# A change to a kernel

A Trainium2 kernel in raw Bass. Each change is traced through the code before it is run; then its result is given, and at the end why.

## The inputs

From the reference program:

~~~python
kernel_name = 'mk_adaln_d1_jaxref_r8_43ea11'
~~~

The reference program's inputs, by name, type and shape:

~~~text
L0_attn_x: float32 [4, 512, 256]
L0_attn_wq: float32 [256, 256]
L0_attn_wk: float32 [256, 64]
L0_attn_wv: float32 [256, 64]
L0_attn_wo: float32 [256, 256]
L0_ffn_gate_w: float32 [16, 256]
L0_ffn_expert_up_w: float32 [16, 352, 256]
L0_ffn_expert_down_w: float32 [16, 256, 176]
L0_ffn_shared_up_w: float32 [704, 256]
L0_ffn_shared_down_w: float32 [256, 352]
L0_c: float32 [4, 256]
L0_wmod: float32 [256, 1536]
~~~

## The kernel

This version passes the check below. Parts that the changes do not touch are left out, as marked.

~~~python
from contextlib import ExitStack
import numpy as np
import concourse.bass as bass
from concourse import mybir
P = 128
ALU = mybir.AluOpType
ACT = mybir.ActivationFunctionType
AX = mybir.AxisListType
F32 = mybir.dt.float32
I32 = mybir.dt.int32
U32 = mybir.dt.uint32
BF16 = mybir.dt.bfloat16
B, T, D = 4, 512, 256
NH, NKV, HD = 32, 8, 8
REP = NH // NKV
DC = D // P
QT = T // P
NT = B * QT
GH = NKV // 2
HH = NH // 2
E, I = 16, 176
G, TOPG, TOPK = 4, 2, 4
I1 = I - P
SCHUNKS = (P, P, 2 * I - 2 * P)
PARTS = 3
VW = HD + 1
TP = T + 64
PR = PARTS * PARTS * HD
KR = PR + PARTS
ROW_KEYS = 3
MR = KR + -(-(P - 1) // ROW_KEYS)
COPIED = 48
MASK_Q = (-2.0 ** 93, -2.0 ** 46, -0.5)
MASK_K = (2.0 ** -62, 2.0 ** -15, 2.0 ** 32)
EPS = 1e-5
NEG = -1e30
REGION = B * T + P
TILES = B * T * TOPK // P + E - 1
XT, YO = 8, 4
I2 = I // 2
ROW = D + 1 + E
DUMMY = E * REGION
ARENA = 40609
SCALE = float(HD) ** -0.5
SA, CA, GA, SB, CB, GB = (DC * n for n in range(6))
HALVES = 2 * B
GROUPS = [(q, kt) for q in range(QT) for kt in (q, *range(q))]
NG = len(GROUPS)
E_TOT = NG * GH
FIRST = {q: GROUPS.index((q, q)) for q in range(QT)}
S_HEADS = {0: 4, 1: 2, 2: 1, 3: 1}
S_PAIRS = {q: HH // (2 * S_HEADS[q]) for q in range(QT)}
S_BASE = {q: sum(S_PAIRS[k] for k in range(q)) for q in range(QT)}
S_TOT = sum(S_PAIRS.values())
WEIGH = {n: (1, n + 8) if n < 2 else (0, n - 2) for n in range(NG)}
LEAVE = {1: (1, 3), 2: (0, 0), 4: (0, 1), 7: (0, 2)}
SLOTS = 4
QBUF = 3
IDLE = 14
def adaln_block(nc, x, wq, wk, wv, wo, gate_t, up_t, down_t, shared_up_t, shared_down_t, c_t, wmod, out):
    q_rows = nc.dram_tensor("q_rows", (B, 2, KR, HH, TP), BF16, kind="Internal").ap()
    k_rows = nc.dram_tensor("k_rows", (B, 2, PARTS, PARTS, HD, GH * T), BF16, kind="Internal").ap()
    mod_rows = nc.dram_tensor("mod_rows", (B, 4 * D), F32, kind="Internal").ap()
    x_rows = nc.dram_tensor("x_rows", (DUMMY + P, ROW), F32, kind="Internal").ap()
    y_sum = [nc.dram_tensor(f"y_sum{i}", (B * T + P, D), F32, kind="Internal").ap() for i in range(2)]
    y_values = nc.dram_tensor("y_values", (2, GH, REP, HD, T), F32, kind="Internal").ap()
    y_totals = nc.dram_tensor("y_totals", (2, GH * REP, T), F32, kind="Internal").ap()
    y_inverse = nc.dram_tensor("y_inverse", (2, GH * REP, T), F32, kind="Internal").ap()
    with ExitStack() as ctx:
        def sb(name, shape, dt=F32):
            return ctx.enter_context(nc.sbuf_tensor(name, shape, dt))
        def sem(name):
            return ctx.enter_context(nc.semaphore(name))
        bank = ctx.enter_context(nc.psum_tensor("bank", [P, 8, 512], F32))
        ident = sb("ident", [P, P])
        earlier = sb("earlier", [P, E, E], BF16)
        before_bf = sb("before_bf", [P, P], BF16)
        ones_bf = sb("ones_bf", [P, P], BF16)
        counts = sb("counts", [P, 3 * E + 2 * TILES + 1])
        eps = sb("eps", [P, 1])
        warm = sb("warm", [P, 1])
        X = sb("X", [P, NT, D])
        gate_bc = sb("gate_bc", [P, B, 4, D])
        mod = sb("mod", [P, 2 * DC, B])
        wo_sb = sb("wo_sb", [P, 2, D])
        ln_st = sb("ln_st", [P, QT, 6])
        ln_mv = sb("ln_mv", [P, QT, 2])
        ln_sd = sb("ln_sd", [P, QT])
        ln_rs = sb("ln_rs", [P, QT])
        arena = sb("arena", [P, ARENA])
        def region(start):
            place = [start]
            def take(*dims, dt=F32):
                n = int(np.prod(dims))
                words = n // 2 if dt == BF16 else n
                piece = arena[:, place[0]:place[0] + words]
                place[0] += words
                assert place[0] <= arena.shape[1]
                if dt != F32:
                    piece = piece.bitcast(dt)
                names = "abcd"[:len(dims)]
                return piece.rearrange(f"p ({' '.join(names)}) -> p {' '.join(names)}", **dict(zip(names, dims)))
            return take
        take = region(0)
        probs = take(SLOTS, GH, T)
        Q = [take(HH, T, dt=BF16) for i in range(QBUF)]
        K = [take(GH, T, dt=BF16) for i in (2, 0, 1)]
        K = [K[1], K[2], K[0]]
        take = region(23552)
        ws_up = take(DC, 4 * I)
        ws_down = take(3, D)
        fill = take(ROW)
        rows = take(NT, ROW)
        V_AT, O_AT = 30369, 34465
        take = region(V_AT)
        V = take(NT, NKV, VW)
        nm_rows = [take(P)[0:HH] for q in range(QT)]
        nm_parts = [take(PARTS, P, dt=BF16)[0:HH] for q in range(QT)]
        take = region(O_AT)
        O = [take(REP, T) for s in range(2)]
        Yp = [take(T) for k in range(2)]
        Y = [take(T) for s in range(2)]
        prod = Yp[0].rearrange("p (i d) -> p i d", i=2)
        negm = [sb(f"negm{s}", [P, QT, HH]) for s in range(2)]
        nm_res = sb("nm_res", [HH, P])
        take = region(0)
        wmod_sb = take(DC, 6 * D)
        mask_q, mask_k = (take(P, dt=BF16) for i in range(2))
        zero_bf = take(T, dt=BF16)
        parts = [region(at_)(3, PARTS, T, dt=BF16) for at_ in (16384, 23552)]
        take = region(26001)
        hT = [take(DC, T) for i in range(2)]
        res = take(3, T)
        wq_sb = take(DC, D)
        wk_sb = take(DC, NKV * HD)
        wv_sb = take(DC, NKV * HD)
        c_sb = take(DC, B)
        sc_sb = take(DC, B)
        take = region(O_AT)
        xn = [take(QT, D) for i in range(2)]
        row_mod = take(4, D)
        row_abs = take(2, D)
        row_sgn = take(2, D)
        counts_i = take(3 * E + 2 * TILES + 1).bitcast(I32)
        take = region(0)
        y_back = take(B, 2, QT, D)
        take = region(0)
        w_up = take(E, DC, 2 * I)
        w_down = [take(E, D) for c in range(2)]
        h2T = [take(DC, T) for b in range(B)]
        h2T = [h2T[1], h2T[2], h2T[0], h2T[3]]
        take = region(V_AT)
        cmp = [take(TILES + 1, E, dt=BF16) for i in range(2)]
        sg = [take(T) for k in range(3)]
        y_shared = take(2, 2, D)
        aT = [region(O_AT + i * REP * T)(3, T) for i in range(2)]
        tail = region(O_AT)
        xt = [tail(ROW) for i in range(XT)]
        xT = [tail(DC, P) for i in range(2)]
        act_g = [tail(I) for i in range(2)]
        actT = [tail(2, P) for i in range(2)]
        yo = [tail(D) for i in range(YO)]
        gate_sb = sb("gate_sb", [P, DC, E])
        norm_st = sb("norm_st", [P, NT, 6])
        norm_mv = sb("norm_mv", [P, NT, 2])
        norm_sd = sb("norm_sd", [P, NT])
        norm_rs = sb("norm_rs", [P, NT])
        rt = sb("rt", [P, 8, QT, E])
        sel_bf = sb("sel_bf", [P, QT, E], BF16)
        taken = sb("taken", [P, E])
        slot_f = sb("slot_f", [P, QT, TOPK])
        minus_half = sb("minus_half", [P, QT])
        slots = sb("slots", [P, NT, TOPK], U32)
        few = sb("few", [P, 8, E])
        big = sb("big", [P, QT, TOPK, E])
        tab = big[0:1].rearrange("p a b c -> p (a b c)")[:, 0:3 * TILES].rearrange("p (a t) -> p a t", a=3)
        totals = sb("totals", [P, 64])[:, :]
        inverse = sb("inverse", [P, 64])[:, :]
        best = sb("best", [P, QT, 8])
        chosen = sb("chosen", [P, QT, 8], U32)
        more = [sb(f"more{i}", [P, QT, G, G], BF16) for i in range(2)]
        pad_row = sb("pad_row", [1, E], I32)
        tile_row = sb("tile_row", [1, TILES], I32)
        tile_expert = sb("tile_expert", [1, TILES], I32)
        names = """norm2 y_mm added norm_st norm_mv centred inverse_sd spread2 rows_turned turned w_in wm_in wg_in c_in wo_in
            const_done silu_c mod_done mod_used gate_mm gate_rows gate_out gate_bc v_ones mask_q mask_k mask_rows mask_in0 mask_in1 mask_in2 zero_out ln_stats ln_sdev xn_ready
            tr_done h_ready qkv_done qkv_high v_done res1 res_out mid_done low_done low_first first_out warmed counted
            s_ready s_free st_ready st_free av_done o_free misc_ready misc_free nm_split y_ready x2_ready
            lg_done soft exp_l route chain pchain inverted p_ready numbered gate_in ws_up_in wu_in wd_in wd_zero
            ws_in filled sh_up sh_silu sh_a sh_down ys_ready ys_out0 ys_out1 y_zero subtracted sel_ready
            pos_done pos_used routed run_done table rows_out pad_out cleared tx_done xT_ready up_done silu_done
            a_ready ta_done aT_ready dn_done yo_ready extra scat0 scat1 fin out_done""".split()
        s = {n: sem(n) for n in names}
# ... lines 194 to 204 left out
        def link(eng, ins):
            chained[0] += 1
            ins.then_inc(s["chain"], 1)
            eng.wait_ge(s["chain"], chained[0])
        def above(eng, signal, count):
            if count > 0:
                eng.wait_ge(signal, count)
        def layer_norm(dve, b, to):
# ... lines 213 to 223 left out
            for i in range(QT):
                last = nc.vector.tensor_scalar(to(i), X[:, b * QT + i, :], ln_mv[:, i, 0:1], ln_rs[:, i:i + 1],
                                               ALU.subtract, ALU.mult)
            last.then_inc(s["xn_ready"], 1)
        MISC, OBANK = 7, 6
# ... lines 229 to 241 left out
        def score_bank(u, tile):
            return 4 + tile % 2 if u < HALVES - 1 else (4, 5, 0, 1)[(tile - E_TOT * u) % 4]
        NORM_AT = {(0, 0): ("stats", 0), (1, 0): ("stats", 1), (2, 0): ("stats", 2), (2, 2): ("stats", 3),
                   (3, 0): ("mean", 0),
                   (6, 0): ("centre", 0), (7, 0): ("centre", 1), (7, 2): ("centre", 2), (8, 0): ("centre", 3)}
        SCALE_AT = {(0, 0): 0, (1, 0): 1, (2, 0): 2, (2, 2): 3}
        def pairs_after(q, slot):
            n = (q + 1) * GH
            return range(slot * S_PAIRS[q] // n, (slot + 1) * S_PAIRS[q] // n)
        def norm_stats(dve, m, i):
            if i == 0:
                dve.wait_ge(*((s["x2_ready"], 2 * m + 2) if m < B - 1 else (s["added"], 4)))
            t = m * QT + i
            nc.vector.bn_stats(norm_st[:, t, :], X[:, t, :]).then_inc(s["norm_st"], 1)
        def norm_mean(dve, m):
            dve.wait_ge(s["norm_st"], QT * m + QT)
            for t in range(m * QT, m * QT + QT):
                last = nc.vector.bn_aggr(norm_mv[:, t, :], norm_st[:, t, :])
            last.then_inc(s["norm_mv"], 1)
        def centre(dve, m, i):
            if i == 0:
                dve.wait_ge(s["norm_mv"], m + 1)
            t = m * QT + i
            nc.vector.scalar_tensor_tensor(out=rows[:, t, 0:D], in0=X[:, t, :], scalar=norm_mv[:, t, 0:1],
                                           in1=gate_bc[:, m, 3, :], op0=ALU.subtract,
                                           op1=ALU.mult).then_inc(s["centred"], 1)
        def scale_rows(dve, m, i):
            if i == 0:
                dve.wait_ge(s["inverse_sd"], m + 1)
                dve.wait_ge(s["centred"], QT * m + QT)
            t = m * QT + i
            nc.vector.scalar_tensor_tensor(out=rows[:, t, 0:D], in0=rows[:, t, 0:D], scalar=norm_rs[:, t:t + 1],
                                           in1=gate_bc[:, m, 2, :], op0=ALU.mult, op1=ALU.add).then_inc(s["norm2"], 1)
        def first_bank(u, pair):
            return (6 if u == 0 else 2) * (pair % 2)
        def max_place(u, q):
            return bank[0:HH, 5, 2 * P:3 * P] if u == 0 and q < QT - 1 else bank[0:HH, MISC, 0:P]
        def products_of(b):
            return 4 + 3 * b
        def parts_of(b):
            return 3 + 2 * b
        def residues_of(b):
            return 3 + b
        PLACE = {}
# ... lines 286 to 294 left out
        with nc.Block() as block:
            @block.sync
            def _(sp):
                def load_x(b):
                    sp.dma_start(X[:, b * QT:b * QT + QT, :], x[b].rearrange("(t p) d -> p t d", p=P)).then_inc(x_in[b], 16)
                def store_keys(b, h, signal):
                    for j in range(PARTS):
                        sp.dma_start(k_rows[b, h, :, j, :, :].rearrange("n d (g t) -> (d g) n t", g=GH),
                                     parts[b % 2][32 * h:32 * h + 32, 2, :, :]).then_inc(signal, 16)
                def store_side(b, h, signal):
                    for n in range(PARTS):
                        sp.dma_start(q_rows[b, h, n * PR // PARTS:(n + 1) * PR // PARTS].rearrange(
                                         "(j d) m t -> (d m) j t", j=PARTS)[:, :, 0:T],
                                     parts[b % 2][:, h, :, :]).then_inc(signal, 16)
                def store_parts(b):
                    sp.wait_ge(s["low_done"], b)
                    for h in range(2):
                        store_keys(b, h, q_out[b])
                        store_side(b, h, q_out[b])
                def load_half(u):
                    b, h, i = u // 2, u % 2, u % QBUF
                    sp.dma_start(Q[i][0:KR, :, :], q_rows[b, h, :, :, 0:T]).then_inc(q_in[i], 16)
                    sp.dma_start(K[i][0:PR, :, :].rearrange("p g t -> p (g t)"),
                                 k_rows[b, h].rearrange("n j d m -> (n j d) m")).then_inc(k_in[i], 16)
# ... lines 319 to 328 left out
                def put_negm(u, q):
                    n = QT * u + q
                    sp.wait_ge(s["nm_split"], 4 * n + 4)
                    for j in range(PARTS):
                        sp.dma_start(Q[u % QBUF][PR + j:PR + j + 1, :, q * P:q * P + P],
                                     nm_parts[q][:, j, :]).then_inc(nm_in[q], 16)
# ... lines 335 to 351 left out
                def spread_inverse(u):
                    h = u % 2
                    sp.wait_ge(s["inverted"], u + 1)
                    sp.dma_start(y_inverse[h].rearrange("n (a t) -> (n a) t", a=P // (GH * REP)), inverse
                                 ).then_inc(i_out[h], 16)
                    sp.wait_ge(i_out[h], 16 * (u // 2 + 1))
                    sp.dma_start(Yp[1][:, :], y_inverse[h].unsqueeze(1).to_broadcast([GH * REP, HD, T])).then_inc(y_in[h], 16)
# ... lines 359 to 451 left out
                def load(t):
                    row = sp.value_load(tile_row[0:1, t:t + 1], min_val=0, max_val=DUMMY)
                    sp.dma_start(xt[t % XT], x_rows[bass.ds(row, P), :]).then_inc(xt_in[t % XT], 16)
# ... lines 455 to 473 left out
            def _(pe):
# ... lines 475 to 481 left out
                def parts_left(b):
                    if b > 0:
                        pe.wait_ge(*((s["res1"], residues_of(b - 1)) if b < 3 else (s["res_out"], b - 2)))
# ... lines 485 to 508 left out
                def project_in(b):
                    project_k(b)
                    project_q(b, 0)
                    project_q(b, 1)
                    project_v(b)
# ... lines 514 to 589 left out
                def half(u):
                    for n, (q, kt) in enumerate(GROUPS):
                        for g in range(GH):
                            slot = GH * (n - FIRST[q]) + g
                            scores(u, n, g)
                            if g == 0:
                                back_, m = WEIGH[n]
                                if u - back_ >= 0:
                                    weigh_values(u - back_, m)
                            if u + 1 < HALVES:
                                for i in pairs_after(q, slot):
                                    scores_for_max(u + 1, q, i)
                            if (n, g) == (0, 2):
                                turn_max(u, QT - 1)
                            elif kt == q and g == 2 and u + 1 < HALVES:
                                turn_max(u + 1, q - 1)
                            if u % 2 == 0 and u > 0 and (n, g) in ((9, 1), (9, 3)):
                                project(u // 2 - 1, g // 2)
                            if u == HALVES - 1:
                                if (n, g) == (0, 3):
                                    turn_rows2(0)
                                if (n, g) == (1, 3):
                                    logits(0)
                                if (n, g) == (2, 1):
                                    turn_rows2(1)
                                if (n, g) == (5, 1):
                                    positions(0)
                                if (n, g) == (6, 1):
                                    logits(1)
                                if (n, g) == (8, 1):
                                    turn_rows2(2)
                def turn_rows2(m):
# ... lines 622 to 628 left out
                    for c in range(DC):
                        k = 2 + c if m < B - 1 else 7 - c
                        for i in range(QT):
                            last = nc.tensor.transpose(bank[:, k, i * P:i * P + P],
                                                       rows[:, m * QT + i, c * P:c * P + P], ident[:, :])
                    last.then_inc(s["rows_turned"], 1)
                def logits(m):
# ... lines 636 to 793 left out
                def expert_of(t):
                    return pe.value_load(tile_expert[0:1, t:t + 1], min_val=0, max_val=E - 1)
# ... lines 796 to 838 left out
                def deviation(b):
                    act.wait_ge(s["ln_stats"], b + 1)
                    nc.scalar.activation(ln_sd[:, :], ln_mv[:, :, 1], ACT.Sqrt,
                                         bias=eps[:, :]).then_inc(s["ln_sdev"], 1)
# ... lines 843 to 859 left out
                def high_sides(b, h0, h1):
                    act.wait_ge(s["qkv_done"], products_of(b - 1) + 2 if b else 2 + h0)
                    nc.scalar.activation(parts[b % 2][:, h0:h1, 0, :], bank[:, 2 + h0:2 + h1, :],
                                         ACT.Copy).then_inc(s["qkv_high"], 1)
                def mid_keys(b):
                    act.wait_ge(s["res1"], residues_of(b) if b else 1)
                    nc.scalar.activation(parts[b % 2][0:64, 2, 1, :], res[0:64, 2, :], ACT.Copy).then_inc(s["mid_done"], 1)
                def mid_sides(b, h0, h1):
                    act.wait_ge(s["res1"], residues_of(b) if b else 2 + h0)
                    nc.scalar.activation(parts[b % 2][:, h0:h1, 1, :], res[:, h0:h1, :], ACT.Copy).then_inc(s["mid_done"], 1)
# ... lines 870 to 876 left out
                def out_whole(b):
                    act.wait_ge(s["low_done"], b - 1)
                    nc.scalar.activation(res[0:64, 2, :], bank[0:64, 4, :], ACT.Copy)
                    nc.scalar.activation(res[:, 0:2, :], bank[:, 2:4, :], ACT.Copy).then_inc(s["res_out"], 1)
# ... lines 881 to 925 left out
                def exponential(m):
                    act.wait_ge(*((s["misc_free"], misc_use["logits", m] + 1) if m < B - 1 else (s["subtracted"], 1)))
                    nc.scalar.activation(rt[:, 0], rt[:, 0], ACT.Exp).then_inc(s["exp_l"], 1)
                def half(u):
                    for n, (q, kt) in enumerate(GROUPS):
                        group = NG * u + n
                        above(act, s["av_done"], group - SLOTS + 1)
                        for g in range(GH):
                            tile = E_TOT * u + GH * n + g
                            act.wait_ge(s["st_ready"], tile + 1)
                            nc.scalar.activation(probs[:, group % SLOTS, g, :], bank[:, score_bank(u, tile), :], ACT.Exp,
                                                 scale=SCALE).then_inc(s["st_free"], 1)
                            if g == 1 and n in LEAVE:
                                back_, left = LEAVE[n]
                                if u - back_ >= 0:
                                    out_of_psum(u - back_, left)
                            if u == HALVES - 1 and (n, g) in ((2, 1), (7, 2)):
                                exponential(n // 7)
# ... lines 944 to 947 left out
                def last_turned():
                    act.wait_ge(s["rows_turned"], B)
                    for c in range(DC):
                        last = nc.scalar.activation(h2T[B - 1][:, c, :], bank[:, 7 - c, :], ACT.Copy)
                    last.then_inc(s["turned"], 1)
                def last_deviation():
                    act.wait_ge(s["norm_mv"], B)
                    nc.scalar.activation(norm_sd[:, (B - 1) * QT:], norm_mv[:, (B - 1) * QT:, 1], ACT.Sqrt,
                                         bias=eps[:, :]).then_inc(s["spread2"], 1)
# ... lines 957 to 992 left out
                def rows_out_of_psum(t):
                    act.wait_ge(s["tx_done"], t + 1)
                    above(act, s["up_done"], t - 1)
                    nc.scalar.activation(xT[t % 2].rearrange("p c n -> p (c n)"), bank[:, t % 2, 0:DC * P],
                                         ACT.Copy).then_inc(s["xT_ready"], 1)
                def silu(t):
                    act.wait_ge(s["up_done"], t + 1)
                    above(act, s["ta_done"], t - 1)
                    nc.scalar.activation(act_g[t % 2], bank[:, 2 + t % 2, 0:I], ACT.Silu).then_inc(s["silu_done"], 1)
                def act_out_of_psum(t):
                    act.wait_ge(s["ta_done"], t + 1)
                    above(act, s["dn_done"], t - 1)
                    nc.scalar.activation(actT[t % 2][0:I2].rearrange("p c n -> p (c n)"), bank[0:I2, 4 + t % 2, 0:2 * P],
                                         ACT.Copy).then_inc(s["aT_ready"], 1)
# ... lines 1007 to 1018 left out
            def _(gp):
                n = [0]
                def step(ins):
                    n[0] += 1
                    ins.then_inc(s["pchain"], 1)
                    gp.wait_ge(s["pchain"], n[0])
                def low(b):
                    mid, low_ = parts[b % 2][:, :, 1, :], parts[b % 2][:, :, 2, :]
                    gp.wait_ge(s["mid_done"], parts_of(b))
                    nc.gpsimd.tensor_tensor(low_[:, 0:2], res[:, 0:2, :], mid[:, 0:2], ALU.subtract)
                    nc.gpsimd.tensor_tensor(low_[0:64, 2], res[0:64, 2, :], mid[0:64, 2],
                                            ALU.subtract).then_inc(s["low_done"], 1)
# ... lines 1031 to 1037 left out
                def mask(u, n, g):
                    block_ = probs[:, (NG * u + n) % SLOTS, g, :].rearrange("p (r t) -> p r t", r=REP)
                    gp.wait_ge(s["st_free"], E_TOT * u + GH * n + g + 1)
                    nc.gpsimd.affine_select(out=block_, in_=block_, compare_op=ALU.is_ge, fill=0.0, base=0,
                                            pattern=[[0, REP], [1, P]], channel_multiplier=-1).then_inc(s["p_ready"], 1)
# ... lines 1043 to 1061 left out
                    nc.gpsimd.tensor_tensor(norm_rs[:, m * QT:m * QT + QT], sd, minus_half[:, :],
                                            ALU.pow).then_inc(s["inverse_sd"], 1)
                step(nc.gpsimd.memset(ident[:, :], 0.0))
                nc.gpsimd.affine_select(out=ident[:, :], in_=ident[:, :], compare_op=ALU.not_equal, fill=1.0,
                                        base=0, pattern=[[-1, P]], channel_multiplier=1).then_inc(s["const_done"], 1)
                gp.wait_ge(s["const_done"], 1)
                def masked(to, signal, count, **how):
                    nc.gpsimd.affine_select(out=to[:, :], in_=to[:, :], **how).then_inc(s[signal], 1)
                    gp.wait_ge(s[signal], count)
                past = 1 - ROW_KEYS * KR
                nc.gpsimd.memset(mask_q[:, :], MASK_Q[0]).then_inc(s["mask_q"], 1)
                gp.wait_ge(s["mask_q"], 1)
                for i in range(2):
                    masked(mask_q, "mask_q", 2 + i, compare_op=ALU.not_equal, fill=MASK_Q[1 + i], base=-past - i,
                           pattern=[[1, P]], channel_multiplier=-ROW_KEYS)
                masked(mask_q, "mask_q", 4, compare_op=ALU.is_ge, fill=0.0, base=past + 1, pattern=[[-1, P]],
                       channel_multiplier=ROW_KEYS)
                top = P // 2
                nc.gpsimd.tensor_copy(Q[0][top:P, 0:2, :].rearrange("p m (t n) -> p (m t) n", n=P),
                                      mask_q[top:P, :].unsqueeze(1).to_broadcast([top, 2 * QT, P])
                                      ).then_inc(s["mask_rows"], 1)
                gp.wait_ge(s["mask_rows"], 1)
                nc.gpsimd.memset(mask_k[:, :], 0.0).then_inc(s["mask_k"], 1)
                gp.wait_ge(s["mask_k"], 1)
                for i in range(ROW_KEYS):
                    masked(mask_k, "mask_k", 2 + i, compare_op=ALU.not_equal, fill=MASK_K[i], base=-past - i,
                           pattern=[[1, P]], channel_multiplier=-ROW_KEYS)
                masked(mask_k, "mask_k", 5, compare_op=ALU.is_ge, fill=1.0, base=-KR, pattern=[[0, P]],
                       channel_multiplier=1)
                nc.gpsimd.memset(zero_bf, 0.0).then_inc(s["mask_k"], 1)
                gp.wait_ge(s["mask_k"], 6)
                nc.gpsimd.tensor_copy(K[0][top:P, :, :].rearrange("p g (t n) -> p (g t) n", n=P),
                                      mask_k[top:P, :].unsqueeze(1).to_broadcast([top, GH * QT, P])
                                      ).then_inc(s["mask_rows"], 1)
                gp.wait_ge(s["mask_rows"], 2)
                step(nc.gpsimd.memset(minus_half[:, :], -0.5))
                step(nc.gpsimd.memset(before_bf[:, :], 1.0))
                step(nc.gpsimd.memset(ones_bf[:, :], 1.0))
                step(nc.gpsimd.memset(earlier[:, :, :], 1.0))
                step(nc.gpsimd.affine_select(out=before_bf[:, :], in_=before_bf[:, :], compare_op=ALU.is_gt,
                                             fill=0.0, base=0, pattern=[[1, P]], channel_multiplier=-1))
                step(nc.gpsimd.affine_select(out=earlier[:, :, :], in_=earlier[:, :, :], compare_op=ALU.is_gt,
                                             fill=0.0, base=0, pattern=[[1, E], [-1, E]], channel_multiplier=0))
                at_ = 0
                for step_, num, cm in ((REGION, E, 0), (P, E, 0), (P, NT, 1), (1, TILES, 0),
                                       (P, TILES, 0), (0, 1, 1)):
                    step(nc.gpsimd.iota(counts_i[:, at_:at_ + num], [[step_, num]], 0, cm))
                    at_ += num
                nc.gpsimd.tensor_copy(counts[:, :], counts_i[:, :]).then_inc(s["counted"], 1)
                low(1)
                residue(2)
                split(0, 0)
                low(2)
                split(0, 1)
                residue(3)
                split(0, 2)
                for u in range(HALVES):
                    for q in range(QT):
                        for g in range(GH):
                            mask(u, FIRST[q], g)
                            if g == 2 and q == 0:
                                split(u, QT - 1)
                            elif g == 2 and u + 1 < HALVES:
                                split(u + 1, q - 1)
                        if (u, q) == (0, 0):
                            low(3)
                        if u in (3, 5) and q == 2:
                            inverse_deviation(u // 2 - 1)
                        if u == HALVES - 1 and q == 1:
                            inverse_deviation(B - 2)
                    if u == 1:
                        gp.wait_ge(s["counted"], 1)
                        gp.wait_ge(q_out[B - 1], 64 * PARTS)
                        nc.gpsimd.memset(fill[:, :], 0.0).then_inc(s["numbered"], 1)
                        gp.wait_ge(s["numbered"], 1)
                        nc.gpsimd.tensor_scalar(fill[:, D:D + 1].bitcast(U32), PLACE["partition"], float(B * T), None,
                                                ALU.add).then_inc(s["filled"], 1)
                        nc.gpsimd.tensor_copy(rows[:, :, D].bitcast(U32), PLACE["token"]).then_inc(s["numbered"], 1)
                        nc.gpsimd.tensor_copy(taken[:, :], PLACE["first"]).then_inc(s["numbered"], 1)
                gp.wait_ge(s["numbered"], 3)
                for m in range(B):
                    gp.wait_ge(s["routed"], m + 1)
                    for i in range(QT):
                        for k in range(TOPK):
                            t = m * QT + i
                            gp.indirect_dma_start(x_rows, bass.IndirectOffsetOnAxis(ap=slots[:, t, k:k + 1], axis=0),
                                                  rows[:, t, :], None).then_inc(s["rows_out"], 16)
                def add_rows(t):
                    gp.wait_ge(s["yo_ready"], t + 1)
                    above(gp, scat[t % 2], 16 * (t // 2))
                    gp.indirect_dma_start(y_sum[t % 2],
                                          bass.IndirectOffsetOnAxis(ap=xt[t % XT][:, D:D + 1].bitcast(U32), axis=0),
                                          yo[t % YO], None, compute_op=ALU.add).then_inc(scat[t % 2], 16)
                gp.wait_ge(s["y_zero"], 32)
                for h in range(2):
                    gp.wait_ge(ys_out[h], 16 * B)
                for t in range(TILES):
                    add_rows(t)
            @block.vector
            def _(dve):
                def norm(b):
                    dve.wait_ge(x_in[b], 16)
                    layer_norm(dve, b, lambda i: xn[b % 2][:, i, :])
                def residue(b):
                    dve.wait_ge(s["qkv_high"], parts_of(b))
                    dve.wait_ge(s["low_first"], 3)
                    mine = parts[b % 2]
                    nc.vector.tensor_tensor(res[:, 0:2, :], bank[:, 2:4, :], mine[:, 0:2, 0, :], ALU.subtract)
                    nc.vector.tensor_tensor(res[0:64, 2, :], bank[0:64, 4, :], mine[0:64, 2, 0, :],
                                            ALU.subtract).then_inc(s["res1"], 1)
                def first(piece):
                    return (0, 64, 2, 4) if piece == 0 else (0, P, piece - 1, piece + 1)
                def first_residue(piece):
                    a, z, c, k = first(piece)
                    dve.wait_ge(s["qkv_high"], piece + 1)
                    nc.vector.tensor_tensor(res[a:z, c, :], bank[a:z, k, :], parts[0][a:z, c, 0, :],
                                            ALU.subtract).then_inc(s["res1"], 1)
                def first_low(piece):
                    a, z, c, k = first(piece)
                    dve.wait_ge(s["mid_done"], piece + 1)
                    dve.wait_ge(s["res1"], piece + 1)
                    nc.vector.tensor_tensor(parts[0][a:z, c, 2, :], res[a:z, c, :], parts[0][a:z, c, 1, :],
                                            ALU.subtract).then_inc(s["low_first"], 1)
                def gate_rows():
                    dve.wait_ge(s["gate_mm"], 1)
                    gates = (bank[0:B, 6, 0:D], bank[0:B, 7, D:2 * D])
                    for k, g_ps in enumerate(gates):
                        nc.vector.tensor_scalar(row_sgn[0:B, k, :], g_ps, 0.0, 2.0, ALU.is_ge, ALU.mult)
                        last = nc.vector.tensor_scalar(row_abs[0:B, k, :], g_ps, -1.0, 0.25, ALU.mult, ALU.max)
                    link(dve, last)
                    for k, g_ps in enumerate(gates):
                        last = nc.vector.tensor_tensor(row_abs[0:B, k, :], g_ps, row_abs[0:B, k, :], ALU.max)
                    nc.vector.tensor_copy(row_mod[0:B, 2, :], bank[0:B, 6, D:2 * D])
                    link(dve, nc.vector.tensor_scalar(row_mod[0:B, 3, :], bank[0:B, 7, 0:D], 1.0, None, ALU.add))
                    nc.vector.scalar_tensor_tensor(out=row_mod[0:B, 0:2, :], in0=row_sgn[0:B], scalar=-1.0,
                                                   in1=row_abs[0:B], op0=ALU.add,
                                                   op1=ALU.mult).then_inc(s["gate_rows"], 1)
                def maxima(u, q, i):
                    heads, n = S_HEADS[q], (q + 1) * P
                    pair = S_TOT * u + S_BASE[q] + i
                    buf = first_bank(u, pair)
                    dve.wait_ge(s["s_ready"], pair + 1)
                    view = bank[:, buf:buf + 2, 0:heads * n].rearrange("p j (i n) -> p j i n", i=heads)
                    to = negm[u % 2][:, q, 2 * i * heads:2 * i * heads + 2 * heads].rearrange("p (j i) -> p j i", j=2)
                    nc.vector.tensor_reduce(to, view, AX.X, ALU.max, negate=True).then_inc(s["s_free"], 1)
                def take_max(u, q):
                    k = QT * u + q
                    dve.wait_ge(s["misc_ready"], misc_use["turn", u, q] + 1)
                    above(dve, s["nm_split"], 4 * (k - QT + 1))
                    nc.vector.tensor_copy(nm_rows[q][:, :], max_place(u, q)).then_inc(s["misc_free"], 1)
                def invert(u):
                    dve.wait_ge(t_in[u % 2], 16 * (u // 2 + 1))
                    nc.vector.reciprocal(inverse, totals).then_inc(s["inverted"], 1)
                def normalise(u):
                    dve.wait_ge(y_in[u % 2], 32 * (u // 2 + 1))
                    nc.vector.tensor_tensor(Y[u % 2][:, :], Yp[0][:, :], Yp[1][:, :], ALU.mult).then_inc(s["y_ready"], 1)
                def residual(b, w):
                    use = misc_use["project", b, w]
                    if (b, w) == (0, 0):
# ... lines 1221 to 1225 left out
                    nc.vector.tensor_tensor(prod[:, :, :], bank[:, MISC, :].rearrange("p (i d) -> p i d", i=2), g1,
                                            ALU.mult).then_inc(s["misc_free"], 1)
                    dve.wait_ge(s["misc_free"], use + 1)
                    nc.vector.tensor_tensor(x_, x_, prod[:, :, :], ALU.add).then_inc(s["x2_ready"], 1)
                def half(u):
                    for n, (q, kt) in enumerate(GROUPS):
                        for g in range(GH):
                            slot = GH * (n - FIRST[q]) + g
                            if u + 1 < HALVES:
                                for i in pairs_after(q, slot):
                                    maxima(u + 1, q, i)
                            if (n, g) == (0, 2):
                                take_max(u, QT - 1)
                            elif kt == q and g == 2 and u + 1 < HALVES:
                                take_max(u + 1, q - 1)
                            if u > 0 and (n, g) == (5, 2):
                                invert(u - 1)
                            if u > 0 and (n, g) == (8, 2):
                                normalise(u - 1)
                            if u % 2 == 0 and u > 0 and (n, g) in ((9, 1), (9, 3)):
                                residual(u // 2 - 1, g // 2)
                            if u in (3, 5) and (n, g) in NORM_AT:
                                what, i = NORM_AT[n, g]
                                if what == "stats":
                                    norm_stats(dve, u // 2 - 1, i)
                                elif what == "mean":
                                    norm_mean(dve, u // 2 - 1)
                                else:
                                    centre(dve, u // 2 - 1, i)
                            if u in (4, 6) and (n, g) in SCALE_AT:
                                scale_rows(dve, u // 2 - 2, SCALE_AT[n, g])
                count = [0]
                def step(ins):
                    count[0] += 1
                    ins.then_inc(s["route"], 1)
                    dve.wait_ge(s["route"], count[0])
                def over(a, k):
                    return a.unsqueeze(2).to_broadcast([P, QT, k])
                expd, score, msk, rank, sel, w, pos, tmp = (rt[:, i] for i in range(8))
                mx, total, inv, kept = (few[:, i, 0:QT] for i in range(4))
                experts = PLACE["tile"][:, 0:E]
                wide = [P, QT, TOPK, E]
                def turned_rows(m):
                    dve.wait_ge(s["rows_turned"], m + 1)
                    for c in range(DC):
                        last = nc.vector.tensor_copy(h2T[m][:, c, :], bank[:, 2 + c, :])
                    last.then_inc(s["turned"], 1)
                def before(v, k, to):
                    mine = v[:, :, 0:k].unsqueeze(3).to_broadcast([P, QT, k, k])
                    other = v[:, :, 0:k].unsqueeze(2).to_broadcast([P, QT, k, k])
                    tri = earlier[:, 0:k, 0:k].unsqueeze(1).to_broadcast([P, QT, k, k])
                    greater, equal = (c[:, :, :, :] for c in more)
                    step(nc.vector.tensor_tensor(greater, other, mine, ALU.is_gt))
                    step(nc.vector.tensor_tensor(equal, other, mine, ALU.is_equal))
                    step(nc.vector.tensor_tensor(equal, equal, tri, ALU.mult))
                    step(nc.vector.tensor_tensor(greater, greater, equal, ALU.add))
                    step(nc.vector.tensor_reduce(to[:, :, 0:k], greater, AX.X, ALU.add))
                def begin(m):
                    dve.wait_ge(*((s["misc_ready"], misc_use["logits", m] + 1) if m < B - 1 else (s["lg_done"], 1)))
                    lg = bank[:, MISC, 0:QT * E].rearrange("p (i e) -> p i e", i=QT)
                    step(nc.vector.tensor_reduce(mx, lg, AX.X, ALU.max))
                    nc.vector.tensor_tensor(expd, lg, over(mx, E), ALU.subtract
                                            ).then_inc(s["misc_free"] if m < B - 1 else s["subtracted"], 1)
                def choose(m, between=None):
                    dve.wait_ge(s["exp_l"], m + 1)
                    step(nc.vector.tensor_reduce(total, expd, AX.X, ALU.add))
                    step(nc.vector.reciprocal(inv, total))
                    step(nc.vector.tensor_tensor(score, expd, over(inv, E), ALU.mult))
                    by_group = score.rearrange("p t (g e) -> p t g e", g=G)
                    step(nc.vector.tensor_reduce(tmp[:, :, 0:G], by_group, AX.X, ALU.max))
                    before(tmp, G, rank)
                    step(nc.vector.tensor_scalar(tmp[:, :, 0:G], rank[:, :, 0:G], float(TOPG), None, ALU.is_lt))
                    step(nc.vector.tensor_tensor(msk.rearrange("p t (g e) -> p t g e", g=G), by_group,
                                                 tmp[:, :, 0:G].unsqueeze(3).to_broadcast([P, QT, G, E // G]),
                                                 ALU.mult))
                    if between:
                        between()
                    for i in range(QT):
                        last = nc.vector.max(best[:, i, :], msk[:, i, :])
                    step(last)
                    for i in range(QT):
                        last = nc.vector.max_index(chosen[:, i, :], best[:, i, :], msk[:, i, :])
                    step(last)
                    step(nc.vector.tensor_tensor(big[:, :, :, :], chosen[:, :, 0:TOPK].unsqueeze(3).to_broadcast(wide),
                                                 experts.unsqueeze(1).unsqueeze(2).to_broadcast(wide), ALU.is_equal))
                    step(nc.vector.tensor_reduce(sel, big.rearrange("p t k e -> p t e k"), AX.X, ALU.add))
                    above(dve, s["misc_ready"], misc_use["positions", m - 1] + 1 if m else 0)
                    nc.vector.tensor_copy(sel_bf[:, :, :], sel).then_inc(s["sel_ready"], 1)
                    step(nc.vector.tensor_reduce(kept, best[:, :, 0:TOPK], AX.X, ALU.add))
                    step(nc.vector.tensor_scalar(mx, kept, 1e-20, None, ALU.add))
                    step(nc.vector.reciprocal(inv, mx))
                    step(nc.vector.tensor_tensor(w, msk, sel, ALU.mult))
                    step(nc.vector.tensor_tensor(rows[:, m * QT:m * QT + QT, D + 1:ROW], w, over(inv, E), ALU.mult))
                def place(m):
                    k = MISC if m < B - 1 else 6
                    dve.wait_ge(*((s["misc_ready"], misc_use["positions", m] + 1) if m < B - 1 else (s["pos_done"], 1)))
                    ps = bank[:, k, 0:QT * E].rearrange("p (t e) -> p t e", t=QT)
                    step(nc.vector.tensor_tensor(pos, ps, taken[:, :].unsqueeze(1).to_broadcast([P, QT, E]), ALU.add))
                    used, count_ = (s["misc_free"], misc_use["positions", m]) if m < B - 1 else (s["pos_used"], 0)
                    nc.vector.tensor_tensor(taken[:, :], taken[:, :], bank[:, k, QT * E:QT * E + E],
                                            ALU.add).then_inc(used, 1)
                    dve.wait_ge(used, count_ + 1)
                    if m == B - 1:
                        nc.vector.tensor_copy(pad_row[:, :], taken[0:1, :]).then_inc(s["run_done"], 1)
                    step(nc.vector.tensor_tensor(big[:, :, :, :], big[:, :, :, :], pos.unsqueeze(2).to_broadcast(wide),
                                                 ALU.mult))
                    step(nc.vector.tensor_reduce(slot_f[:, :, :], big[:, :, :, :], AX.X, ALU.add))
                    nc.vector.tensor_copy(slots[:, m * QT:m * QT + QT, :], slot_f[:, :, :]).then_inc(s["routed"], 1)
                def last_residual(w):
                    dve.wait_ge(s["y_mm"], w + 1)
                    g1 = gate_bc[:, B - 1, 0, :].unsqueeze(1).to_broadcast([P, 2, D])
                    t = (B - 1) * QT + 2 * w
                    nc.vector.tensor_tensor(prod[:, :, :], bank[:, 7 - w, :].rearrange("p (i d) -> p i d", i=2), g1,
                                            ALU.mult).then_inc(s["added"], 1)
                    dve.wait_ge(s["added"], 2 * w + 1)
                    nc.vector.tensor_tensor(X[:, t:t + 2, :], X[:, t:t + 2, :], prod[:, :, :],
                                            ALU.add).then_inc(s["added"], 1)
                    dve.wait_ge(s["added"], 2 * w + 2)
                def shared_gated(n, k):
                    w = SCHUNKS[k]
                    dve.wait_ge(s["sh_silu"], 3 * n + k + 1)
                    if n >= 2:
                        dve.wait_ge(s["sh_down"], 2 * n - 2)
                    nc.vector.tensor_tensor(aT[n % 2][0:w, k, :], bank[0:w, 2 * k + 1, :], sg[k][0:w],
                                            ALU.mult).then_inc(s["sh_a"], 1)
                def tables():
                    n, tiles, start, end = (few[:, i, :] for i in range(4, 8))
                    step(nc.vector.tensor_tensor(n, taken[:, :], PLACE["first"], ALU.subtract))
                    square = [P, E, E]
                    ee = cmp[0][:, 0:E, :]
                    step(nc.vector.tensor_tensor(ee, n.unsqueeze(2).to_broadcast(square),
                                                 PLACE["k128"].unsqueeze(1).to_broadcast(square), ALU.is_gt))
                    step(nc.vector.tensor_reduce(tiles, ee, AX.X, ALU.add))
                    step(nc.vector.tensor_tensor(ee, earlier[:, :, :], tiles.unsqueeze(1).to_broadcast(square),
                                                 ALU.mult))
                    step(nc.vector.tensor_reduce(start, ee, AX.X, ALU.add))
                    step(nc.vector.tensor_tensor(end, start, tiles, ALU.add))
                    wide = [1, TILES, E]
                    past, weighed = (c[0:1, 0:TILES, :] for c in cmp)
                    step(nc.vector.tensor_tensor(past, PLACE["tile"][0:1].unsqueeze(2).to_broadcast(wide),
                                                 end[0:1].unsqueeze(1).to_broadcast(wide), ALU.is_ge))
                    step(nc.vector.tensor_tensor(weighed, past, tiles[0:1].unsqueeze(1).to_broadcast(wide), ALU.mult))
                    step(nc.vector.tensor_reduce(tab[:, 0, :], past, AX.X, ALU.add))
                    step(nc.vector.tensor_reduce(tab[:, 1, :], weighed, AX.X, ALU.add))
                    step(nc.vector.scalar_tensor_tensor(out=tab[:, 2, :], in0=tab[:, 1, :], scalar=-float(P),
                                                        in1=PLACE["tile128"][0:1], op0=ALU.mult, op1=ALU.add))
                    step(nc.vector.scalar_tensor_tensor(out=tab[:, 1, :], in0=tab[:, 0, :], scalar=float(REGION),
                                                        in1=tab[:, 2, :], op0=ALU.mult, op1=ALU.add))
                    step(nc.vector.tensor_scalar(tile_row[:, :], tab[:, 1, :], float(DUMMY), None, ALU.min))
                    nc.vector.tensor_scalar(tile_expert[:, :], tab[:, 0, :], float(E - 1), None,
                                            ALU.min).then_inc(s["table"], 1)
                link(dve, nc.vector.memset(eps[:, :], EPS))
                nc.vector.memset(V, 1.0).then_inc(s["v_ones"], 1)
                norm(0)
                dve.wait_ge(s["mod_done"], 1)
                mod_ps = bank[:, 7, 0:2 * DC * B].rearrange("p (m b) -> p m b", b=B)
                nc.vector.tensor_copy(mod[:, SA:SA + DC, :], mod_ps[:, SA:SA + DC, :]).then_inc(s["mod_used"], 1)
                nc.vector.tensor_scalar(mod[:, CA:CA + DC, :], mod_ps[:, CA:CA + DC, :], 1.0, None,
                                        ALU.add).then_inc(s["mod_used"], 1)
                norm(1)
                first_residue(0)
                first_residue(1)
                first_low(0)
                first_low(1)
                first_residue(2)
                first_low(2)
                norm(2)
                norm(3)
                gate_rows()
                residue(1)
                for q in range(QT):
                    for i in range(S_PAIRS[q]):
                        maxima(0, q, i)
                    if q > 0:
                        take_max(0, q - 1)
                for u in range(HALVES - 1):
                    half(u)
                u = HALVES - 1
                dve.wait_ge(s["numbered"], 3)
                take_max(u, QT - 1)
                turned_rows(0)
                begin(0)
                for i in range(QT):
                    norm_stats(dve, 2, i)
                norm_mean(dve, 2)
                choose(0)
                turned_rows(1)
                place(0)
                for i in range(QT):
                    centre(dve, 2, i)
                begin(1)
                for i in range(QT):
                    scale_rows(dve, 2, i)
                invert(u - 1)
                choose(1, lambda: turned_rows(2))
                normalise(u - 1)
                begin(2)
                place(1)
                choose(2)
                shared_gated(0, 0)
                shared_gated(0, 1)
                place(2)
                shared_gated(0, 2)
                dve.wait_ge(y_in[1], 32 * B)
                for q in range(QT):
                    nc.vector.reciprocal(Yp[1][:, q * P:q * P + P],
                                         Yp[1][:, q * P:q * P + P]).then_inc(s["inverted"], 1)
                dve.wait_ge(s["inverted"], HALVES - 1 + QT)
                normalise(u)
                shared_gated(1, 0)
                shared_gated(1, 1)
                last_residual(0)
                last_residual(1)
                for i in range(QT):
                    norm_stats(dve, B - 1, i)
                norm_mean(dve, B - 1)
                for i in range(QT):
                    centre(dve, B - 1, i)
                dve.wait_ge(s["spread2"], B)
                nc.vector.reciprocal(norm_rs[:, (B - 1) * QT:], norm_sd[:, (B - 1) * QT:]).then_inc(s["inverse_sd"], 1)
                for i in range(QT):
                    scale_rows(dve, B - 1, i)
                shared_gated(1, 2)
                begin(B - 1)
                choose(B - 1)
                place(B - 1)
                for k in range(3):
                    shared_gated(2, k)
                tables()
                for k in range(3):
                    shared_gated(3, k)
                dve.wait_ge(s["sh_down"], 2 * B)
                def gated(t):
                    dve.wait_ge(s["silu_done"], t + 1)
                    nc.vector.tensor_tensor(act_g[t % 2], bank[:, 2 + t % 2, I:2 * I], act_g[t % 2],
                                            ALU.mult).then_inc(s["a_ready"], 1)
                def weigh(t):
                    e = dve.value_load(tile_expert[0:1, t:t + 1], min_val=0, max_val=E - 1)
                    dve.wait_ge(s["dn_done"], t + 1)
                    above(dve, scat[t % 2], 16 * ((t - YO) // 2 + 1))
                    nc.vector.tensor_scalar(yo[t % YO], bank[:, 6 + t % 2, 0:D], xt[t % XT][:, bass.ds(e + D + 1, 1)],
                                            None, ALU.mult).then_inc(s["yo_ready"], 1)
                dve.wait_ge(s["table"], 1)
                gated(0)
                for t in range(TILES + 1):
                    if t + 1 < TILES:
                        gated(t + 1)
                    if t > 0:
                        weigh(t - 1)
                for b in range(B):
                    x_b = X[:, b * QT:b * QT + QT, :]
                    g2 = gate_bc[:, b, 1, :].unsqueeze(1).to_broadcast([P, QT, D])
                    dve.wait_ge(back[b], 32)
                    nc.vector.tensor_tensor(y_back[:, b, 0], y_back[:, b, 0], y_back[:, b, 1],
                                            ALU.add).then_inc(s["fin"], 1)
                    dve.wait_ge(s["fin"], 3 * b + 1)
                    nc.vector.tensor_tensor(y_back[:, b, 0], y_back[:, b, 0], g2, ALU.mult).then_inc(s["fin"], 1)
                    dve.wait_ge(s["fin"], 3 * b + 2)
                    nc.vector.tensor_tensor(x_b, x_b, y_back[:, b, 0], ALU.add).then_inc(s["fin"], 1)
def kernel(L0_attn_x, L0_attn_wq, L0_attn_wk, L0_attn_wv, L0_attn_wo, L0_ffn_gate_w, L0_ffn_expert_up_w,
# ... lines 1486 to 1489 left out
    def cols(w, *dims, order):
        a = np.asarray(w)
        n = a.shape[0]
        return a.reshape(n, *dims).transpose(0, *(1 + i for i in order)).reshape(n, -1)
# ... lines 1494 to 1504 left out
    args = [nc.dram_tensor(k, v.shape, mybir.dt.from_np(v.dtype), kind="ExternalInput").ap() for k, v in arrays.items()]
    out = nc.dram_tensor("out", (B, T, D), F32, kind="ExternalOutput").ap()
# ... lines 1507 to 1510 left out
~~~

## The check

Each version is built for the chip and then run in the instruction-level simulator with its race detector on. The run must end, and the outputs must be finite and agree with the reference within bounds. A version can fail by a data race, a semaphore race, a deadlock, NaN or inf, wrong values, a read of memory that it has not written, or a refusal by the build. The simulator fills memory that was never written with NaN and refuses most reads of bytes that still belong to an earlier tile.

## Change 1, to the kernel above

~~~diff
--- before.py
+++ after.py
@@ -38,9 +38,9 @@
 TILES = B * T * TOPK // P + E - 1
 XT, YO = 8, 4
 I2 = I // 2
-ROW = D + 1 + E
+ROW = 288
 DUMMY = E * REGION
-ARENA = 40609
+ARENA = 40864
 SCALE = float(HD) ** -0.5
 SA, CA, GA, SB, CB, GB = (DC * n for n in range(6))
 HALVES = 2 * B
@@ -111,7 +111,7 @@
         ws_down = take(3, D)
         fill = take(ROW)
         rows = take(NT, ROW)
-        V_AT, O_AT = 30369, 34465
+        V_AT, O_AT = 30624, 34720
         take = region(V_AT)
         V = take(NT, NKV, VW)
         nm_rows = [take(P)[0:HH] for q in range(QT)]
@@ -1138,7 +1138,8 @@
                                                 ALU.add).then_inc(s["filled"], 1)
                         nc.gpsimd.tensor_copy(rows[:, :, D].bitcast(U32), PLACE["token"]).then_inc(s["numbered"], 1)
                         nc.gpsimd.tensor_copy(taken[:, :], PLACE["first"]).then_inc(s["numbered"], 1)
-                gp.wait_ge(s["numbered"], 3)
+                        nc.gpsimd.memset(rows[:, :, D + 1 + E:], 0.0).then_inc(s["numbered"], 1)
+                gp.wait_ge(s["numbered"], 4)
                 for m in range(B):
                     gp.wait_ge(s["routed"], m + 1)
                     for i in range(QT):
@@ -1315,7 +1316,7 @@
                     step(nc.vector.tensor_scalar(mx, kept, 1e-20, None, ALU.add))
                     step(nc.vector.reciprocal(inv, mx))
                     step(nc.vector.tensor_tensor(w, msk, sel, ALU.mult))
-                    step(nc.vector.tensor_tensor(rows[:, m * QT:m * QT + QT, D + 1:ROW], w, over(inv, E), ALU.mult))
+                    step(nc.vector.tensor_tensor(rows[:, m * QT:m * QT + QT, D + 1:D + 1 + E], w, over(inv, E), ALU.mult))
                 def place(m):
                     k = MISC if m < B - 1 else 6
                     dve.wait_ge(*((s["misc_ready"], misc_use["positions", m] + 1) if m < B - 1 else (s["pos_done"], 1)))
@@ -1401,7 +1402,7 @@
                 for u in range(HALVES - 1):
                     half(u)
                 u = HALVES - 1
-                dve.wait_ge(s["numbered"], 3)
+                dve.wait_ge(s["numbered"], 4)
                 take_max(u, QT - 1)
                 turned_rows(0)
                 begin(0)
~~~

### Trace

1. The hunks in order.
 - Hunk 1: `ROW` goes from 256+1+16 = 273 to 288, and `ARENA` from 40609 to 40864. This reshapes `x_rows`, `fill`, `rows` and `xt`.
 - Hunk 2: `V_AT` 30369 → 30624 and `O_AT` 34465 → 34720. Everything taken from these two starts moves: V, nm_rows, nm_parts, cmp, sg, y_shared, O, Yp, Y, aT, xn, row_mod, row_abs, row_sgn, counts_i and the tail buffers.
 - Hunk 3: a GpSimd memset of `rows[:, :, 273:288]` increments `numbered`, and the GpSimd wait becomes 4.
 - Hunk 4: the weight write is bounded to columns 257:273.
 - Hunk 5: the vector wait on `numbered` becomes 4.

2. Arena sums from 23552.
 - `ws_up` takes 2·704 = 1408, to 24960. `ws_down` takes 768, to 25728. `fill` takes 288, to 26016. `rows` takes 16·288 = 4608, to 30624, which is the new `V_AT`.
 - V takes 1152, nm_rows 512 and nm_parts 768, ending at 33056, below 34720.
 - cmp 1280 + sg 1536 + y_shared 1024 = 3840, below the 4096 between the two starts.
 - O 4096 + Yp 1024 + Y 1024 = 6144 from 34720 gives 40864, exactly `ARENA`. The assert `place[0] <= arena.shape[1]` holds.

3. SBUF total, since the limit may be near.
 - The arena is 40864·4 = 163456 bytes per partition.
 - X and gate_bc take 32768 together, wo_sb 2048, rt 2048, and the constants through `warm` 2372.
 - With the remaining printed tensors, everything outside the arena comes to about 45036, for a total near 208492.
 - The Trainium skill's SBUF page gives about 208 KiB usable, 212992 bytes. Some 4500 bytes remain, and rounding of the small tensors costs only a few hundred. It fits; the growth was 1020 bytes.

4. `take = region(26001)` was not moved, while `fill` now ends at 26016. Does `fill` trample hT[0]?
 - hT starts at 26001, so `fill` columns 273 to 287 share words 26001..26015 with hT[0]. This overlap is new.
 - The writer is `nc.gpsimd.memset(fill[:, :], 0.0)` at u == 1, after `gp.wait_ge(q_out[B - 1], 64 * PARTS)`.
 - hT[0]'s last user by the two-buffer rotation would be batch 2. The projections run k, q, q, v for each batch, so the stores of batch 3 imply its q products, which follow batch 2's products on TensorE.
 - The TensorE page says matmuls start and complete in program order. The overlap is therefore ordered.

5. hT[1] and wv_sb may still be read by `project_v(3)`, which follows the q products behind `q_out[3]`. Do the new tail columns land there early?
 - The new memset covers 26016+288t+273 to +287. At t = 0 that is 26289..26303 (hT[0]); at t = 3, 27153..27167 (hT[1]); at t = 7, 28305..28319 (res); at t = 14, 30321..30335 (wv_sb, 30225..30353); at t = 15, 30609..30623, beyond sc_sb's end at 30369.
 - Before this block, the u = 1 trip of the q loop has run `mask(1, ...)`, whose wait is `st_free >= E_TOT * u + GH * n + g + 1`, past 40.
 - Those exponentials need scores of half 1. The PE call order of the projections against those scores is not printed, but the scores for half 1 take in batch 0 only.
 - A firmer chain is wanted for batch 3. The column-D copy is at 26272+288t here. In the old layout it was at 26257+273t, which gives 27076 at t = 3 (hT[1]) and 30352 at t = 15 (wv_sb).

6. Closing the question of step 5.
 - The added memset sits after that copy on the same queue, behind the same waits, and touches the same early buffers: hT[0], hT[1], res, wq_sb, wv_sb. `fill` adds only hT[0].
 - The PE order that separates half 1's scores from `project_v(3)` is in unprinted driver lines. Nothing in the diff issues a write earlier than the existing ones, and the loads of halves follow the projections they need. No fault can be rested on it.

7. Are the new columns written before every whole-row read?
 - `rows[:, t, :]` is read by the indirect DMA after `gp.wait_ge(s["numbered"], 4)`.
 - Columns 0:256 come from `centre`/`scale_rows`, column 256 from the token copy, 257:273 from `choose`, and 273:288 from the memset. `routed` follows the weight write on the vector engine, through `step`'s waits. All 288 are covered.
 - `fill` is memset whole, so its columns 273 to 287 are zero. The DMA lines that spread `fill` are left out.

8. `numbered` counts: the fill memset gives 1, the token copy 2, `taken` 3 and the tail memset 4.
 - The inner wait for 1 follows a single issued increment. The waits for 4 need every increment, so no subset can satisfy them. The block runs once, at u == 1, so 4 is reached and nothing hangs.
 - A wait on `numbered` in an unprinted line cannot be judged.

9. Operands. The memset is fp32 on [P, 16, 15] in SBUF with partitions in dim 0, legal on GpSimd. Its neighbours write other columns, so the lack of a barrier between Q7 cores does not matter. `centre` from u = 3 writes 0:256 only. The weight write has shape [P, 4, 16] on both sides; left as `D + 1:ROW` it would have been 31 wide.

10. The tail buffers, relative to `O_AT`: xt 0..2304, xT ..2816, act_g ..3168, actT ..3680, yo ..4704. Old values: 2184, 2696, 3048, 3560, 4584. Which overlaps are new?
 - aT[0] is 0..1536, shared with xt[0..5] before (xt[5] at 1365) and now (1440). aT[1] is 2048..3584, shared with xt[7] before (1911..2184) and now (2016..2304). xt[6], at 1728..2016, touches neither. The sets are unchanged.
 - actT[1] now reaches 3680, into O[1]'s last words. O[1] left by DMA before `y_in[1]` could reach `32 * B`.
 - yo[3] is 4448..4704 and newly enters Yp[1] at 4608. Yp[1]'s last reader is `normalise(7)` on the vector engine. `last_residual` then waits on `y_mm`, which follows `y_ready`, and `weigh(3)` comes much later on the same queue. That ordering is complete.

11. Early users of `O_AT`, namely xn, row_mod, row_abs, row_sgn and counts_i, keep their offsets relative to O, Yp and Y. V no longer abuts sc_sb; the 255 words between belong to `rows` alone.

12. DRAM: `x_rows` is (34944, 288), about 40 MB. Row indices are unchanged and scaled by the new pitch; `load` copies [P, 288] into [P, 288]. `bass.ds(e + D + 1, 1)` reaches column 272 at e = 15, inside xt.

13. Weighing. No certain fault was found. The riskiest new access is the `fill` memset over hT[0]'s first 15 words; `gp.wait_ge(q_out[B - 1], 64 * PARTS)`, with TensorE's program order, closes it. What remains open is an unprinted line that assumes 273 columns or waits on `numbered`. The forecast is a pass.

Verdict before the run: it passes the check (chance of passing: 89 in 100).

### Result

The version passed the check. It also gave the right result on a Trainium2 chip.

## Why change 1 passed

A near version read memory that it had not written, or went out of bounds:

~~~text
RuntimeError: Attempt to read data for sbuf tensor arena (id: 21) accessed memory that's partially uninitialized
~~~

From that version to this one:

~~~diff
--- before.py
+++ after.py
@@ -1139,5 +1139,6 @@
                         nc.gpsimd.tensor_copy(rows[:, :, D].bitcast(U32), PLACE["token"]).then_inc(s["numbered"], 1)
                         nc.gpsimd.tensor_copy(taken[:, :], PLACE["first"]).then_inc(s["numbered"], 1)
-                gp.wait_ge(s["numbered"], 3)
+                        nc.gpsimd.memset(rows[:, :, D + 1 + E:], 0.0).then_inc(s["numbered"], 1)
+                gp.wait_ge(s["numbered"], 4)
                 for m in range(B):
                     gp.wait_ge(s["routed"], m + 1)
@@ -1402,5 +1403,5 @@
                     half(u)
                 u = HALVES - 1
-                dve.wait_ge(s["numbered"], 3)
+                dve.wait_ge(s["numbered"], 4)
                 take_max(u, QT - 1)
                 turned_rows(0)
~~~

The most fragile point is the row scatter. `rows[:, t, :]` is copied whole by the indirect DMA, and with `ROW = 288` each row has columns 273 to 287, which no computation fills. `centre` and `scale_rows` write 0:256, the token copy writes 256, and `choose` now stops at `D + 1 + E`, that is 273.

The added `memset(rows[:, :, D + 1 + E:], 0.0)` fills the remaining 15 columns. Its increment makes the count 4, and GpSimd waits for 4 before the scatters.

The near version lacks that memset and waits for 3. Its message, "partially uninitialized" in `arena`, fits a whole-row read; the message does not name the instruction. Stale words from earlier tenants could hide the hole in some rows but not in all. Row 15's pad, words 30609 to 30623, lies above `sc_sb`'s end at 30369 and below `V_AT`. Rows 10 and 11 have pads in `res` chunk 2, where the printed writes reach only partitions 0 to 63. The scatter of row 10 is the likely first failure (not run by name).

The rule comes from the check: reading never-written memory can fail a version. Printed consumers of `xt` use columns up to 272 at most, so no printed arithmetic uses the pad. The chip result given is for the passing version only.

The trace in hindsight. The forecast was right. Step 7 decided it by covering all 288 columns, and step 8 added the count of 4. Step 13 instead ranked the `fill` overlap with hT[0] as the riskiest access; the near run points to the pad columns.

Step 10 is false in "into O[1]'s last words": relative to `O_AT`, O[1] is 2048..4096, and actT[1] at 3424..3680 lies inside it, as the old 3304..3560 did. Its list of new overlaps also leaves out yo[1]: at 3936..4192 it newly enters Yp[0], which starts at 4096 (the old yo[1] was 3816..4072). The last printed user of Yp[0] is `last_residual`, through `prod`, earlier on the same vector queue and behind its waits on `added`, so that overlap is ordered too.

Steps 4, 5 and 10 rested partly on left-out projection and value-sending lines. The pass settles for the simulator that these overlaps raised no fault, and that no unprinted line broke on 273 columns or on `numbered`.

To carry over. When a row is padded and still copied whole, check that every pad column is written before the first copy, and that the wait counts that write; leftovers of earlier buffers may cover only some rows.
